# A change to a kernel

A Trainium2 kernel in raw Bass. Each change is traced through the code before it is run; then its result is given, and at the end why.

## The inputs

The reference program's inputs, by name, type and shape:

~~~text
x: float32 [6250, 64]
src: int32 [100000]
dst: int32 [100000]
edge_attr_32: float32 [100000, 32]
edge_type_2: int32 [100000]
L0_gnn_relation_emb: float32 [2, 64]
L0_gnn_att_w: float32 [128, 1]
L0_gnn_att_b: float32 [1]
L0_gnn_W_w: float32 [64, 64]
L0_gnn_W_b: float32 [64]
L1_gnn_ew1: float32 [160, 64]
L1_gnn_eb1: float32 [64]
L1_gnn_ew2: float32 [64, 64]
L1_gnn_eb2: float32 [64]
L1_gnn_nw1: float32 [128, 64]
L1_gnn_nb1: float32 [64]
L1_gnn_nw2: float32 [64, 64]
L1_gnn_nb2: float32 [64]
~~~

## The kernel

This version passes the check below. Parts that the changes do not touch are left out, as marked.

~~~python
import concourse.bass as bass
from concourse import mybir
from contextlib import ExitStack
f32 = mybir.dt.float32
i32 = mybir.dt.int32
bf16 = mybir.dt.bfloat16
ALU = mybir.AluOpType
ACT = mybir.ActivationFunctionType
AX = mybir.AxisListType
N = 6250
E = 100000
D = 64
A = 32
P = 128
HI = -(-N // P)
TG = 16
GE = TG * P
EG = -(-E // GE)
EJ = EG * TG
TAIL = (E - (EG - 1) * GE) // TG
WIN = 2 * P
NB = HI + 1
B2 = 3 * NB // 4
ST = 832
SG = ST // TG
SS = ST + TG
FULL = E // P
R = D + A + 4
KEY, DST, TYP0, TYP1 = range(D + A, R)
TT = 7
C7 = 7
NC = HI // C7
W = D + 1
SLOTS = TG
L1B = 7
RANK_STEPS = 8
SPLIT_STEPS = 4
EPS = 1e-05
# ... lines 39 to 41 left out
def bass_gnn_two_layers(nc, x, src, dst, attr, etype, rel, att_w, att_b, WT, W_b,
                        ew1, eb1, ew2, eb2, nw1, nb1, nw2, nb2, out):
    sorted_rec = nc.dram_tensor("sorted_rec", (P * SS, R), f32, kind="Internal").ap()
    q_table = nc.dram_tensor("q_table", (HI * P, D), f32, kind="Internal").ap()
    tile_dram = nc.dram_tensor("tile_dram", (2, TT * P), i32, kind="Internal").ap()
# ... lines 47 to 49 left out
    with ctx:
        def sb(name, shape, dt=f32):
            return ctx.enter_context(nc.sbuf_tensor(name, shape, dt))
        def sem(name):
            return ctx.enter_context(nc.semaphore(name))
        def sems(name, n):
            return [sem(f"{name}{k}") for k in range(n)]
        def merged(ap):
            return ap.rearrange("p a b -> p (a b)")
# ... lines 59 to 75 left out
        count = sb("count", [P, NB])
# ... lines 77 to 83 left out
        before = sb("before", [P, NB])
# ... lines 85 to 110 left out
        ident = sb("ident", [P, P])
        ident_h = sb("ident_h", [P, P], bf16)
        hot_all = sb("hot_all", [P, 2, TG * P])
        hot = [hot_all[:, s, :].rearrange("p (t e) -> p t e", e=P) for s in range(2)]
        win_hot = [hot_all[:, s, :].bitcast(bf16).rearrange("p (w e) -> p w e", w=2) for s in range(2)]
        both = [sb(f"both{s}", [P, TG, 2 * D]) for s in range(2)]
        zeros = sb("zeros", [P, 512], bf16)
        zero_rec = sb("zero_rec", [P, 1, R])
        acc0 = sb("acc0", [P, HI + SLOTS, 2 * D])
        junk_dve, junk_act, hi_h = (merged(acc0[:, 8 * n:8 * n + 4, :]).bitcast(bf16)[:, 0:EJ] for n in range(3))
        xs = sb("xs", [P, HI, D])
        att = sb("att", [P, 2, HI])
# ... lines 123 to 128 left out
        W65 = sb("W65", [W, D])
        Eab = sb("Eab", [W, 2 * D])
        ec_blk = sb("ec_blk", [P, 4, D])
        ew2_65 = sb("ew2_65", [W, D])
        na65 = sb("na65", [W, D])
        nb64 = sb("nb64", [D, D])
        nw2_65 = sb("nw2_65", [W, D])
        eps = sb("eps", [P, 1])
        x1 = sb("x1", [P, HI, W])
        x1T = early[0:W, :]
        ptab = sb("ptab", [P, HI, D])
        acc1 = sb("acc1", [P, HI + 3 * L1B, W])
        aggr = [sb(f"aggr{s}", [P, C7, W]) for s in range(2)]
        part = [hot_all[:, 0, r * C7 * D:(r + 1) * C7 * D].rearrange("p (h d) -> p h d", d=D) for r in range(2)]
        tmp, th = (merged(both[s][:, 0:4, :])[:, 0:C7 * D].rearrange("p (h d) -> p h d", d=D) for s in range(2))
        mean = sb("mean", [P, C7])
        var = sb("var", [P, HI])
        dev = sb("dev", [P, HI])
        rstd = sb("rstd", [P, HI])
        srec1 = [merged(rec[s][:, :, :])[:, 0:TG * (A + 4)].rearrange("p (t r) -> p t r", r=A + 4) for s in range(2)]
        qrow = [merged(both[s][:, 0:8, :]).rearrange("p (t d) -> p t d", d=D) for s in range(2)]
        pre = [merged(both[s][:, 8:16, :]).rearrange("p (t d) -> p t d", d=D) for s in range(2)]
        attrT = [acc0[:, 8 * s:8 * s + 4, :] for s in range(2)]
        hrow = [merged(acc0[:, 16 + 10 * s:16 + 10 * s + 9, :])[:, 0:TG * W].rearrange("p (t w) -> p t w", w=W) for s in range(2)]
        hotT = acc0[:, 36:52, :]
        q_out = merged(acc0[:, 40:65, :])[:, 0:HI * D].rearrange("p (h d) -> p h d", d=D)
        agT = hot_all[0:D, 0, 0:C7 * P]
        hidT = hot_all[0:W, 0, P * 8:P * 8 + C7 * P]
        hT = hot_all[0:W, 1, 0:C7 * P]
        nT = hT
        psum = ctx.enter_context(nc.psum_tensor("psum", [P, 8, 512], f32))
        banks = psum[:, :, :].rearrange("p b n -> p (b n)")
        win_T = [banks[:, 1024 * s:1024 * (s + 1)].bitcast(bf16) for s in range(2)]
        CW = C7 * P
        pair = lambda b: banks[:, 512 * b:512 * b + CW]
# ... lines 164 to 194 left out
        agg_step = sem("agg_step")
        n_agg = sem("n_agg")
        n_T1 = sem("n_T1")
        n_T1c = sem("n_T1c")
        n_lin = sem("n_lin")
        n_th = sem("n_th")
        n_step = sem("n_step")
        n_dev = sem("n_dev")
        n_x1 = sem("n_x1")
        n_T2 = sem("n_T2")
        n_T2c = sem("n_T2c")
        n_pq = sem("n_pq")
        n_p = sem("n_p")
        n_q = sem("n_q")
# ... lines 209 to 229 left out
        f_hidc = sem("f_hidc")
        f_out = sem("f_out")
        f_step = sem("f_step")
        f_dev = sem("f_dev")
        f_ready = sem("f_ready")
        stored = sem("stored")
        at = {}
        block = ctx.enter_context(nc.Block())
        def zero_last_tiles(eng, start, stop, done):
            eng.wait_ge(prep, at["ends"])
            eng.wait_ge(tail_zeroed, 16)
            ends = [eng.alloc_register(f"end{k}") for k in range(C7)]
            with eng.Fori(start, stop) as i:
                eng.load(ends, ends_i[0:1, bass.ts(i, C7)])
                for k in range(C7):
                    end = eng.snap(ends[k], min_val=0, max_val=ST - 1)
                    eng.dma_start(by_tile[:, bass.ds(end, 1), :], zero_rec[:, :, :]).then_inc(done, 16)
        @block.vector
        def _(dve):
            def chain(semaphore, start=0):
                n = [0]
                def step(ins):
                    n[0] += 1
                    ins.then_inc(semaphore, 1)
                    dve.wait_ge(semaphore, start + n[0])
                return step, n
# ... lines 256 to 310 left out
                def rstep(ins):
                    m[0] += 1
                    ins.then_inc(rank_step, 1)
                    dve.wait_ge(rank_step, g * RANK_STEPS + m[0])
# ... lines 315 to 328 left out
            def window_matrices(g, s, n_slot):
                dve.wait_ge(dstT_done, g + 1)
                if n_slot is not None:
                    dve.wait_ge(x_rows_done, g - 1)
                for w in range(2):
                    ins = dve.tensor_scalar(win_hot[s][:, w, :], win_T[s], iota_w[:, w:w + 1], None, ALU.is_equal)
                ins.then_inc(win_hot_ready, 1)
            def split_window(g, s, n_slot):
                m = [0]
                def sstep(ins):
                    m[0] += 1
                    ins.then_inc(split_step, 1)
                    dve.wait_ge(split_step, g * SPLIT_STEPS + m[0])
# ... lines 342 to 348 left out
            def indices(g, s, n_slot):
                if n_slot is not None:
                    dve.wait_ge(x_gathered[s], 16 * TG * n_slot)
                dve.tensor_copy(gidx[s][:, :], meta[:, bass.ts(g, TG), 1]).then_inc(xidx_ready, 1)
            def places(fast):
                def group(g, s, n_slot):
                    if fast:
                        window_matrices(g, s, n_slot)
                        split_window(g, s, n_slot)
                    else:
                        indices(g, s, n_slot)
                    rank(g, s, n_slot)
# ... lines 361 to 391 left out
            at["att"] = n[0]
            dve.memset(acc0[:, :, :], 0.0).then_inc(added0, 1)
            for s in range(2):
                dve.memset(aggr[s][:, :, D:W], 1.0)
# ... lines 396 to 398 left out
            def hot_matrix(s, key):
                return dve.tensor_tensor(hot[s][:, :, :], iota_bc, key.unsqueeze(2).to_broadcast([P, TG, P]), ALU.is_equal)
            def edges0(g, s, n_slot, first):
                dve.wait_ge(srec0_in[s], 16 * n_slot)
                if not first:
                    dve.wait_ge(sums0, g - 1)
                hot_matrix(s, rec[s][:, :, KEY]).then_inc(hot0_ready, 1)
            def add0(g, s):
                h0 = dve.value_load(tile_hi[0:1, bass.ds(g * TG, 1)], min_val=0, max_val=HI - 1)
                dve.wait_ge(sums0, g + 1)
                dve.wait_ge(added0, g + 1)
                view = merged(acc0[:, :, :])[:, bass.ds(h0 * (2 * D), SLOTS * 2 * D)]
                dve.tensor_tensor(view, banks[:, 2048 * s:2048 * s + SLOTS * 2 * D], view, ALU.add).then_inc(added0, 1)
            dve.wait_ge(table_in, 32)
            for s in range(2):
# ... lines 414 to 417 left out
                    add0(2 * i + s - 2, s)
            for s in range(2):
                add0(SG - 2 + s, s)
            def centre(rstep, rows, target, hs):
                rstep(dve.tensor_reduce(mean[:, :], rows, AX.X, ALU.add))
                rstep(dve.tensor_scalar(mean[:, :], mean[:, :], 1.0 / D, None, ALU.mult))
                rstep(dve.tensor_tensor(target, rows, mean[:, :].unsqueeze(2).to_broadcast([P, C7, D]), ALU.subtract))
                rstep(dve.tensor_tensor(tmp[:, :, :], target, target, ALU.mult))
                rstep(dve.tensor_reduce(var[:, hs], tmp[:, :, :], AX.X, ALU.add))
            step, n = chain(n_step)
            chunks = [slice(c * C7, (c + 1) * C7) for c in range(NC)]
            for c, hs in enumerate(chunks):
                dve.wait_ge(n_th, c + 1)
                step(dve.tensor_tensor(th[:, :, :], th[:, :, :], xs[:, hs, :], ALU.add))
                centre(step, th[:, :, :], x1[:, hs, 0:D], hs)
                at["th", c] = n[0] - 2
            at["var"] = n[0]
            dve.wait_ge(n_dev, 1)
            step(dve.reciprocal(rstd[:, :], dev[:, :]))
            for c in range(NC + 1):
                if c < NC:
                    hs = chunks[c]
                    dve.tensor_tensor(x1[:, hs, 0:D], x1[:, hs, 0:D], rstd[:, hs].unsqueeze(2).to_broadcast([P, C7, D]), ALU.mult).then_inc(n_x1, 1)
                if c >= 1:
                    dve.wait_ge(n_p, c)
                    dve.tensor_copy(q_out[:, chunks[c - 1], :], pair(4 + 2 * ((c - 1) % 2)).rearrange("p (h w) -> p h w", w=2 * D)[:, :, D:2 * D]).then_inc(n_q, 1)
            def edges1(g, s, n_slot, first):
                dve.wait_ge(srec1_in[s], 16 * n_slot)
                if not first:
                    dve.wait_ge(rows1_in[s], 16 * TG * (n_slot - 1))
                dve.tensor_copy(gidx[s][:, :], srec1[s][:, :, DST - D]).then_inc(idx1_ready, 1)
                if not first:
                    dve.wait_ge(sums1, g - 1)
                hot_matrix(s, srec1[s][:, :, KEY - D]).then_inc(hot1_ready, 1)
            def add_q(g, s, n_slot, first):
                dve.wait_ge(rows1_in[s], 16 * TG * n_slot)
                for q in range(4):
                    dve.wait_ge(pre_done, 4 * g + q + 1)
                    if not first:
                        dve.wait_ge(h_ready, 4 * g + q - 7)
                    dve.tensor_tensor(pre[s][:, 4 * q:4 * q + 4, :],
                                      psum[:, 6 + q % 2, 0:4 * D].rearrange("p (t d) -> p t d", d=D),
                                      qrow[s][:, 4 * q:4 * q + 4, :], ALU.add).then_inc(pre_added, 1)
            def add1(g):
                h0 = dve.value_load(tile_hi[0:1, bass.ds(g * TG, 1)], min_val=0, max_val=HI - 1)
                dve.wait_ge(sums1, g + 1)
                dve.wait_ge(added1, g + 1)
                view = merged(acc1[:, :, :])[:, bass.ds(h0 * W, 3 * L1B * W)].rearrange("p (b n) -> p b n", b=3)
                dve.tensor_tensor(view, psum[:, 0:3, 0:L1B * W], view, ALU.add).then_inc(added1, 1)
            for s in range(2):
                edges1(s, s, 1, True)
# ... lines 469 to 478 left out
                add_q(SG - 2 + s, s, SG // 2, False)
                add1(SG - 2 + s)
            step, n = chain(f_step)
            for c, hs in enumerate(chunks):
                dve.wait_ge(f_out, c + 1)
                step(dve.tensor_tensor(th[:, :, :], psum[:, 6 + c % 2, 0:C7 * D].rearrange("p (h d) -> p h d", d=D), x1[:, hs, 0:D], ALU.add))
                at["out", c] = n[0]
                centre(step, th[:, :, :], xs[:, hs, :], hs)
            at["var1"] = n[0]
            dve.wait_ge(f_dev, 1)
            step(dve.reciprocal(rstd[:, :], dev[:, :]))
            for hs in chunks:
                dve.tensor_tensor(xs[:, hs, :], xs[:, hs, :], rstd[:, hs].unsqueeze(2).to_broadcast([P, C7, D]), ALU.mult).then_inc(f_ready, 1)
        @block.sync
        def _(sp):
            sp.wait_ge(memset_done, 3)
            for a, t, done in ((src, src_i, src_loaded), (dst, dst_i, loaded), (etype, typ_i, loaded)):
                full = a[0:(EG - 1) * GE].rearrange("(g p k) -> p g k", p=P, k=TG)
                sp.dma_start(t[:, 0:EG - 1, :], full).then_inc(done, 16)
                sp.dma_start(t[0:TAIL, EG - 1, :], a[(EG - 1) * GE:E].rearrange("(p k) -> p k", k=TG)).then_inc(done, 16)
            sp.wait_ge(memset_done, 15)
            sp.wait_ge(src_loaded, 32)
            last = (HI - 1) * P
            sp.dma_start(xs[:, 0:HI - 1, :], x[0:last, :].rearrange("(h p) d -> p h d", p=P)).then_inc(node_in, 16)
            sp.dma_start(xs[0:N - last, HI - 1, :], x[last:N, :]).then_inc(node_in, 16)
            sp.dma_start(attw_b[:, :, :], att_w.rearrange("(h d) o -> o h d", h=2).to_broadcast([P, 2, D])).then_inc(node_in, 16)
            sp.dma_start(attb_b[:, :], att_b.unsqueeze(0).to_broadcast([P, 1])).then_inc(node_in, 16)
            sp.dma_start(rel_b[:, :, :], rel.unsqueeze(0).to_broadcast([P, 2, D])).then_inc(node_in, 16)
            for w, b, t in ((WT, W_b, W65[:, :]), (ew1[0:D, :], eb1, Eab[:, 0:D]), (ew2, eb2, ew2_65[:, :]),
                            (nw1[0:D, :], nb1, na65[:, :]), (nw2, nb2, nw2_65[:, :])):
                sp.dma_start(t[0:D, :], w).then_inc(node_in, 16)
                sp.dma_start(t[D:W, :], b.unsqueeze(0)).then_inc(node_in, 16)
            sp.dma_start(Eab[0:D, D:2 * D], ew1[D:2 * D, :]).then_inc(node_in, 16)
            sp.dma_start(nb64[:, :], nw1[D:2 * D, :]).then_inc(node_in, 16)
            for q in range(4):
                sp.dma_start(ec_blk[A * q:A * (q + 1), q, :], ew1[2 * D:2 * D + A, :]).then_inc(node_in, 16)
            attr_v = attr.rearrange("e a -> (e a)")
            def load_attr(g, s):
                sp.dma_start(merged(attr_in[s][:, :, :]),
                             attr_v[bass.ts(g, GE * A)].rearrange("(p n) -> p n", p=P)).then_inc(attr_loaded[s], 16)
            def load_window(g, s):
                first = sp.value_load(win_i[0:1, bass.ds(g, 1)], min_val=0, max_val=N - WIN)
                sp.dma_start(xwin[s][:, :, :], x[bass.ds(first, WIN), :].rearrange("(w p) d -> p w d", p=P)).then_inc(xwin_in[s], 16)
# ... lines 522 to 555 left out
            def load_sorted0(g, s):
                sp.dma_start(merged(rec[s][:, :, :]), by_lane[:, bass.ts(g, TG * R)]).then_inc(srec0_in[s], 16)
            def load_sorted1(g, s):
                sp.dma_start(srec1[s], by_tile[:, bass.ts(g, TG), D:R]).then_inc(srec1_in[s], 16)
# ... lines 560 to 570 left out
            for c in range(NC):
                sp.wait_ge(n_q, c + 1)
                sp.dma_start(q_table.rearrange("(h p) d -> p h d", p=P)[:, c * C7:(c + 1) * C7, :],
                             q_out[:, c * C7:(c + 1) * C7, :]).then_inc(q_stored, 16)
            with sp.Fori(1, SG // 2) as i:
                for s in range(2):
# ... lines 577 to 579 left out
            for c in range(NC):
                sp.wait_ge(f_ready, c + 1)
                rows = min(C7 * P, N - c * C7 * P)
                full = rows // P
                o = out[c * C7 * P:c * C7 * P + full * P, :].rearrange("(h p) d -> p h d", p=P)
                sp.dma_start(o, xs[:, c * C7:c * C7 + full, :]).then_inc(stored, 16)
                if rows % P:
                    sp.dma_start(out[N - rows % P:N, :], xs[0:rows % P, HI - 1, :]).then_inc(stored, 16)
            sp.wait_ge(stored, 16 * (NC + 1))
        @block.gpsimd
        def _(pool):
# ... lines 591 to 602 left out
            pool.memset(first_row[:, :], 0.0).then_inc(memset_done, 1)
            pool.memset(zeros[:, :], 0.0).then_inc(memset_done, 1)
            pool.memset(ec_blk[:, :, :], 0.0).then_inc(memset_done, 1)
            pool.memset(eps[:, :], EPS).then_inc(memset_done, 1)
            pool.memset(Eab[:, :], 0.0).then_inc(memset_done, 1)
            pool.memset(xs[:, HI - 1, :], 0.0).then_inc(memset_done, 1)
            pool.wait_ge(memset_done, 15)
            pool.memset(reset[:, :, 0:1], 0.0).then_inc(memset_done, 1)
# ... lines 611 to 620 left out
            landed = pool.alloc_register("landed")
            def gather(table, rows, index, done):
                for k in range(TG):
                    pool.indirect_dma_start(
                        out=rows[:, k, 0:D], out_offset=None, in_=table,
                        in_offset=bass.IndirectOffsetOnAxis(ap=index[:, k:k + 1], axis=0)).then_inc(done, 16)
            def scatter(s):
                for k in range(TG):
                    pool.indirect_dma_start(
                        out=sorted_rec, out_offset=bass.IndirectOffsetOnAxis(ap=place[s][:, k:k + 1], axis=0),
                        in_=rec[s][:, k, :], in_offset=None).then_inc(scattered[s], 16)
            def scatters(fast):
# ... lines 633 to 635 left out
                def one(s, first=False):
                    pool.reg_add(group, group, 1)
                    if not fast:
                        pool.wait_ge(zeroed, 16)
                        pool.wait_ge(xidx_ready, group)
                        if not first:
                            pool.wait_ge(scattered[s], used)
                        gather(x, rec[s], gidx[s], x_gathered[s])
                        pool.wait_ge(zeroed, 16)
# ... lines 645 to 672 left out
            def types0(g, s, n_slot, first):
                pool.wait_ge(srec0_in[s], 16 * n_slot)
                if not first:
                    pool.wait_ge(sums0, g - 1)
                for r, word in enumerate((TYP0, TYP1)):
                    ins = pool.tensor_tensor(both[s][:, :, r * D:(r + 1) * D], rec[s][:, :, 0:D],
                                             rec[s][:, :, word].unsqueeze(2).to_broadcast([P, TG, D]), ALU.mult)
                ins.then_inc(both0_ready, 1)
            for s in range(2):
                types0(s, s, 1, True)
            with pool.Fori(1, SG // 2) as i:
                for s in range(2):
                    types0(2 * i + s, s, i + 1, False)
            pool.wait_ge(att_ready, 1)
            pool.wait_ge(added0, SG + 1)
            for c in range(NC):
                hs = slice(c * C7, (c + 1) * C7)
                for r in range(2):
                    if c >= 1:
                        pool.wait_ge(n_agg, c)
                    pool.tensor_tensor(part[r][:, :, :], acc0[:, hs, r * D:(r + 1) * D],
                                       att[:, r, hs].unsqueeze(2).to_broadcast([P, C7, D]), ALU.mult).then_inc(agg_step, 1)
                pool.wait_ge(agg_step, 2 * c + 2)
                if c >= 2:
                    pool.wait_ge(n_T1, c - 1)
                pool.tensor_tensor(aggr[c % 2][:, :, 0:D], part[0][:, :, :], part[1][:, :, :], ALU.add).then_inc(n_agg, 1)
            pool.wait_ge(q_stored, 16 * NC)
            pool.wait_ge(sums0, SG)
            for s in range(2):
# ... lines 702 to 705 left out
            with pool.Fori(1, SG // 2) as i:
                for s in range(2):
# ... lines 708 to 710 left out
                    pool.wait_ge(idx1_ready, group)
                    pool.wait_ge(pre_added, used)
                    gather(q_table, qrow[s], gidx[s], rows1_in[s])
        @block.scalar
        def _(act):
            act.wait_ge(memset_done, 4)
            act.wait_ge(src_loaded, 32)
            act.dma_start(by_tile[:, FULL:SS, :], zero_rec[:, :, :].to_broadcast([P, SS - FULL, R])).then_inc(tail_zeroed, 16)
            act.wait_ge(prep, at["hi"])
            for k, b in enumerate(range(B2, NB)):
# ... lines 721 to 725 left out
            def make_rec(g, s, n_slot, fast):
                act.wait_ge(attr_loaded[s], 16 * (1 if n_slot is None else n_slot + 1))
                if n_slot is not None:
                    act.wait_ge(scattered[s], 16 * TG * n_slot)
                act.activation(rec[s][:, :, D:D + A], attr_in[s][:, :, :], ACT.Copy)
                ins = act.activation(rec[s][:, :, D + A:R], meta[:, bass.ts(g, TG), :], ACT.Copy)
                if fast:
                    act.wait_ge(x_rows_done, g + 1)
                    ins = act.activation(rec[s][:, :, 0:D], banks[:, 2048 + 1024 * s:3072 + 1024 * s].rearrange("p (t d) -> p t d", d=D), ACT.Copy)
                ins.then_inc(rec_ready, 1)
            def records(fast):
                make_rec(0, 0, None, fast)
                make_rec(1, 1, None, fast)
                with act.Fori(1, EG // 2) as i:
                    for s in range(2):
                        make_rec(2 * i + s, s, i, fast)
                make_rec(EG - 1, 0, EG // 2, fast)
# ... lines 743 to 746 left out
            with act.Else():
                records(False)
            act.wait_ge(att_step, at["att"])
            for r in range(2):
                ins = act.activation(att[:, r, :], xw[:, :], ACT.Sigmoid, bias=relw[:, r:r + 1])
            ins.then_inc(att_ready, 1)
            for c in range(NC + 1):
                if c >= 1:
                    act.wait_ge(n_lin, c)
                    if c >= 2:
                        act.wait_ge(n_step, at["th", c - 2])
                    act.activation(th[:, :, :], psum[:, 2 + (c - 1) % 2, 0:C7 * D].rearrange("p (h d) -> p h d", d=D), ACT.Tanh).then_inc(n_th, 1)
                if c < NC:
                    act.wait_ge(n_T1, c + 1)
                    act.activation(nT[:, :], pair(0)[0:W], ACT.Copy).then_inc(n_T1c, 1)
            act.wait_ge(n_step, at["var"])
            act.activation(dev[:, :], var[:, :], ACT.Sqrt, bias=eps[:, :], scale=1.0 / D).then_inc(n_dev, 1)
            for c in range(NC + 1):
                if c < NC:
                    act.wait_ge(n_T2, c + 1)
                    act.activation(x1T[:, c * CW:(c + 1) * CW], pair(2 * (c % 2))[0:W], ACT.Copy).then_inc(n_T2c, 1)
                if c >= 1:
                    act.wait_ge(n_pq, c)
                    act.activation(ptab[:, (c - 1) * C7:c * C7, :], pair(4 + 2 * ((c - 1) % 2)).rearrange("p (h w) -> p h w", w=2 * D)[:, :, 0:D], ACT.Copy).then_inc(n_p, 1)
            act.wait_ge(q_stored, 16 * NC)
            for s in range(2):
                act.activation(hrow[s][:, :, D:W], ones[:, 0:TG].unsqueeze(2), ACT.Copy).then_inc(ones_set, 1)
            def edge_group(g, s, n_slot, first):
                act.wait_ge(srec1_in[s], 16 * n_slot)
                if not first:
                    act.wait_ge(attrT_done, g - 1)
                act.activation(attr_in[s][:, :, :], srec1[s][:, :, 0:A], ACT.Copy).then_inc(attr_packed, 1)
                act.wait_ge(attrT_done, g + 1)
                if not first:
                    act.wait_ge(pre_done, 4 * (g - 1))
                act.activation(attrT[s], psum[:, 5, :].rearrange("p (q e) -> p q e", e=P), ACT.Copy).then_inc(attrT_copied, 1)
                for q in range(4):
                    act.wait_ge(hotT_done, 4 * g + q + 1)
                    if not (first and s == 0):
                        act.wait_ge(pre_done, 4 * g + q - 3)
                    act.activation(hotT[:, 4 * q:4 * q + 4, :], psum[:, 3 + q % 2, :].rearrange("p (t e) -> p t e", e=P), ACT.Copy).then_inc(hotT_copied, 1)
                for q in range(4):
                    act.wait_ge(pre_added, 4 * g + q + 1)
# ... lines 790 to 797 left out
            act.wait_ge(sums1, SG)
            act.activation(hidT[D:W, :], x1T[D:W, 0:CW], ACT.Copy).then_inc(ones_set, 1)
            for c in range(NC + 2):
                if 0 <= c - 2 < NC:
                    act.wait_ge(f_hid, c - 1)
                    act.activation(hidT[0:D].rearrange("p (b n) -> p b n", b=2), psum[0:D, 4:6, 0:CW // 2], ACT.Relu).then_inc(f_hidc, 1)
                if 0 <= c - 1 < NC:
                    act.wait_ge(f_ag, c)
                    act.activation(agT.rearrange("p (b n) -> p b n", b=2), psum[0:D, 2:4, 0:CW // 2], ACT.Copy).then_inc(f_agc, 1)
                if c < NC:
                    act.wait_ge(f_T, c + 1)
                    act.activation(hT, pair(0)[0:W], ACT.Copy).then_inc(f_Tc, 1)
            act.wait_ge(f_step, at["var1"])
            act.activation(dev[:, :], var[:, :], ACT.Sqrt, bias=eps[:, :], scale=1.0 / D).then_inc(f_dev, 1)
        @block.tensor
        def _(pe):
            pe.wait_ge(memset_done, MEMSETS)
            pe.wait_ge(prep, at["count"])
            pe.matmul(psum[:, 0, 0:NB], lower[:, :], count[:, :], start=True, stop=True)
            pe.matmul(psum[:, 0, 64:64 + NB], ones[:, :], count[:, :], start=True, stop=True).then_inc(sums_ready, 1)
            pe.wait_ge(prep, at["dst"])
            pe.matmul(psum[:, 1, 0:EG], first_row[:, :],
                      meta[:, :, 1].rearrange("p (g k) -> p g k", k=TG)[:, :, 0], start=True, stop=True).then_inc(sums_ready, 1)
            pe.wait_ge(prep, at["outside"])
            pe.matmul(psum[:, 2, 0:1], ones[:, :], outside[:, :], start=True, stop=True).then_inc(sums_ready, 1)
            def dst_rows(g, s, first=False):
                if not first:
                    pe.wait_ge(win_hot_ready, g - 1)
                for k in range(TG):
                    ins = pe.transpose(win_T[s][:, k * P:(k + 1) * P],
                                       in_win[:, bass.ds(g * TG + k, 1)].to_broadcast([P, P]), ident_h[:, :])
                ins.then_inc(dstT_done, 1)
            def x_rows(g, s, n_slot):
                pe.wait_ge(win_hot_ready, g + 1)
                pe.wait_ge(split_step, (g + 1) * SPLIT_STEPS)
                if n_slot is not None:
                    pe.wait_ge(rec_ready, g - 1)
                for k in range(TG):
                    for n in range(6):
                        ins = pe.matmul(banks[:, 2048 + 1024 * s + k * D:2048 + 1024 * s + (k + 1) * D],
                                        win_hot[s][:, n // 3, k * P:(k + 1) * P], xpart[s][:, n % 3, n // 3, :],
                                        start=(n == 0), stop=(n == 5))
                ins.then_inc(x_rows_done, 1)
# ... lines 841 to 857 left out
            def load_tiles(regs, table, g, top):
                pe.load(regs, table[0:1, bass.ts(g, TG)])
                return [pe.snap(r, min_val=0, max_val=top) for r in regs]
            def sums_of_group0(g, s, first):
                slots = load_tiles(slot_regs, tile_slot, g, SLOTS - 1)
                if not first:
                    pe.wait_ge(added0, g)
                for b in range(4):
                    pe.matmul(psum[:, 4 * s + b, :], zeros[:, 0:P], zeros[:, :], start=True, stop=False, skip_group_check=True)
                pe.wait_ge(hot0_ready, g + 1)
                pe.wait_ge(both0_ready, g + 1)
                for k in range(TG):
                    ins = pe.matmul(banks[:, 2048 * s:2048 * s + 2048][:, bass.ts(slots[k], 2 * D)], hot[s][:, k, :], both[s][:, k, :],
                                    start=False, stop=True, skip_group_check=True)
                ins.then_inc(sums0, 1)
# ... lines 873 to 877 left out
                    sums_of_group0(2 * i + s, s, False)
            pe.wait_ge(node_in, 16 * 21)
            pe.wait_ge(added0, SG + 1)
            for c in range(NC + 1):
                if c >= 1:
                    pe.wait_ge(n_T1c, c)
                    if c >= 3:
                        pe.wait_ge(n_th, c - 2)
                    for h in range(C7):
                        ins = pe.matmul(psum[:, 2 + (c - 1) % 2, h * D:(h + 1) * D], nT[:, h * P:(h + 1) * P], W65[:, :], start=True, stop=True)
                    ins.then_inc(n_lin, 1)
                if c < NC:
                    pe.wait_ge(n_agg, c + 1)
                    for h in range(C7):
                        ins = pe.transpose(banks[0:W, h * P:(h + 1) * P], aggr[c % 2][:, h, :], ident[:, :])
                    ins.then_inc(n_T1, 1)
            pe.wait_ge(n_th, NC)
            for c in range(NC + 1):
                if c < NC:
                    pe.wait_ge(n_x1, c + 1)
                    if c >= 2:
                        pe.wait_ge(n_T2c, c - 1)
                    for h in range(C7):
                        ins = pe.transpose(pair(2 * (c % 2))[0:W, h * P:(h + 1) * P], x1[:, c * C7 + h, :], ident[:, :])
                    ins.then_inc(n_T2, 1)
                if c >= 1:
                    pe.wait_ge(n_T2c, c)
                    if c >= 3:
                        pe.wait_ge(n_p, c - 2)
                        pe.wait_ge(n_q, c - 2)
                    for h in range(C7):
                        t = (c - 1) * C7 + h
                        ins = pe.matmul(pair(4 + 2 * ((c - 1) % 2))[:, h * P:(h + 1) * P], x1T[:, t * P:(t + 1) * P], Eab[:, :], start=True, stop=True)
                    ins.then_inc(n_pq, 1)
            pe.wait_ge(n_q, NC)
            pe.wait_ge(n_p, NC)
            ptab_w = merged(ptab[:, :, :])
            def slot_at(v):
                return v * W + (v // L1B) * (512 - L1B * W)
# ... lines 917 to 927 left out
                def transpose_hot(q):
                    if not (first and s == 0 and q < 2):
                        pe.wait_ge(hotT_copied, 4 * g + q - 1)
                    for k in range(4):
                        ins = pe.transpose(psum[:, 3 + q % 2, k * P:(k + 1) * P], hot[s][:, 4 * q + k, :], ident[:, :])
                    ins.then_inc(hotT_done, 1)
                def values(q):
                    if q == 0:
                        pe.wait_ge(attrT_copied, g + 1)
                    if not (first and s == 0 and q < 2):
                        pe.wait_ge(pre_added, 4 * g + q - 1)
                    bank = psum[:, 6 + q % 2, 0:4 * D]
                    pe.matmul(bank, attrT[s][:, q, :], merged(ec_blk[:, :, :]), start=True, stop=False, skip_group_check=True)
                    pe.wait_ge(hotT_copied, 4 * g + q + 1)
                    for k in range(4):
                        ins = pe.matmul(bank[:, k * D:(k + 1) * D], hotT[:, 4 * q + k, :],
                                        ptab_w[:, bass.ts(his[4 * q + k], D)], start=False, stop=True, skip_group_check=True)
                    ins.then_inc(pre_done, 1)
# ... lines 946 to 971 left out
            H = CW // 2
# ... lines 973 to 1004 left out
MEMSETS = 21
_INS = ["x", "src", "dst", "edge_attr_32", "edge_type_2", "L0_gnn_relation_emb", "L0_gnn_att_w", "L0_gnn_att_b",
        "L0_gnn_W_wT", "L0_gnn_W_b", "L1_gnn_ew1", "L1_gnn_eb1", "L1_gnn_ew2", "L1_gnn_eb2", "L1_gnn_nw1",
        "L1_gnn_nb1", "L1_gnn_nw2", "L1_gnn_nb2"]
def kernel(**inputs):
# ... lines 1010 to 1015 left out
    for name in _INS:
        a = np.ascontiguousarray(inputs[name])
        arrays[f"in_{name}"] = a
        args.append(nc.dram_tensor(f"in_{name}", a.shape, mybir.dt.from_np(a.dtype), kind="ExternalInput").ap())
    out = nc.dram_tensor("out_nodes", (N, D), f32, kind="ExternalOutput").ap()
# ... lines 1021 to 1024 left out
~~~

## The check

Each version is built for the chip and then run in the instruction-level simulator with its race detector on. The run must end, and the outputs must be finite and agree with the reference within bounds. A version can fail by a data race, a semaphore race, a deadlock, NaN or inf, wrong values, a read of memory that it has not written, or a refusal by the build. The simulator fills memory that was never written with NaN and refuses most reads of bytes that still belong to an earlier tile.

## Change 1, to the kernel above

~~~diff
--- before.py
+++ after.py
@@ -133,29 +133,29 @@
         na65 = sb("na65", [W, D])
         nb64 = sb("nb64", [D, D])
         nw2_65 = sb("nw2_65", [W, D])
-        eps = sb("eps", [P, 1])
         x1 = sb("x1", [P, HI, W])
         x1T = early[0:W, :]
         ptab = sb("ptab", [P, HI, D])
         acc1 = sb("acc1", [P, HI + 3 * L1B, W])
         aggr = [sb(f"aggr{s}", [P, C7, W]) for s in range(2)]
         part = [hot_all[:, 0, r * C7 * D:(r + 1) * C7 * D].rearrange("p (h d) -> p h d", d=D) for r in range(2)]
-        tmp, th = (merged(both[s][:, 0:4, :])[:, 0:C7 * D].rearrange("p (h d) -> p h d", d=D) for s in range(2))
+        th = [merged(both[s][:, 0:4, :])[:, 0:C7 * D].rearrange("p (h d) -> p h d", d=D) for s in range(2)]
+        tmp = merged(both[0][:, 4:8, :])[:, 0:C7 * D].rearrange("p (h d) -> p h d", d=D)
         mean = sb("mean", [P, C7])
-        var = sb("var", [P, HI])
-        dev = sb("dev", [P, HI])
-        rstd = sb("rstd", [P, HI])
+        var = [sb(f"var{s}", [P, C7]) for s in range(2)]
+        power = sb("power", [P, C7])
+        rstd = [sb(f"rstd{s}", [P, C7]) for s in range(2)]
         srec1 = [merged(rec[s][:, :, :])[:, 0:TG * (A + 4)].rearrange("p (t r) -> p t r", r=A + 4) for s in range(2)]
         qrow = [merged(both[s][:, 0:8, :]).rearrange("p (t d) -> p t d", d=D) for s in range(2)]
         pre = [merged(both[s][:, 8:16, :]).rearrange("p (t d) -> p t d", d=D) for s in range(2)]
         attrT = [acc0[:, 8 * s:8 * s + 4, :] for s in range(2)]
         hrow = [merged(acc0[:, 16 + 10 * s:16 + 10 * s + 9, :])[:, 0:TG * W].rearrange("p (t w) -> p t w", w=W) for s in range(2)]
         hotT = acc0[:, 36:52, :]
-        q_out = merged(acc0[:, 40:65, :])[:, 0:HI * D].rearrange("p (h d) -> p h d", d=D)
+        q_out = merged(acc0[:, 0:25, :])[:, 0:HI * D].rearrange("p (h d) -> p h d", d=D)
         agT = hot_all[0:D, 0, 0:C7 * P]
         hidT = hot_all[0:W, 0, P * 8:P * 8 + C7 * P]
         hT = hot_all[0:W, 1, 0:C7 * P]
-        nT = hT
+        nT = [hT, hot_all[0:W, 1, 8 * P:8 * P + C7 * P]]
         psum = ctx.enter_context(nc.psum_tensor("psum", [P, 8, 512], f32))
         banks = psum[:, :, :].rearrange("p b n -> p (b n)")
         win_T = [banks[:, 1024 * s:1024 * (s + 1)].bitcast(bf16) for s in range(2)]
@@ -199,7 +199,7 @@
         n_lin = sem("n_lin")
         n_th = sem("n_th")
         n_step = sem("n_step")
-        n_dev = sem("n_dev")
+        n_rstd = sem("n_rstd")
         n_x1 = sem("n_x1")
         n_T2 = sem("n_T2")
         n_T2c = sem("n_T2c")
@@ -230,7 +230,7 @@
         f_hidc = sem("f_hidc")
         f_out = sem("f_out")
         f_step = sem("f_step")
-        f_dev = sem("f_dev")
+        f_rstd = sem("f_rstd")
         f_ready = sem("f_ready")
         stored = sem("stored")
         at = {}
@@ -418,29 +418,30 @@
                     add0(2 * i + s - 2, s)
             for s in range(2):
                 add0(SG - 2 + s, s)
-            def centre(rstep, rows, target, hs):
-                rstep(dve.tensor_reduce(mean[:, :], rows, AX.X, ALU.add))
-                rstep(dve.tensor_scalar(mean[:, :], mean[:, :], 1.0 / D, None, ALU.mult))
-                rstep(dve.tensor_tensor(target, rows, mean[:, :].unsqueeze(2).to_broadcast([P, C7, D]), ALU.subtract))
-                rstep(dve.tensor_tensor(tmp[:, :, :], target, target, ALU.mult))
-                rstep(dve.tensor_reduce(var[:, hs], tmp[:, :, :], AX.X, ALU.add))
+            def centre(nstep, rows, target, b):
+                nstep(dve.tensor_reduce(mean[:, :], rows, AX.X, ALU.add))
+                nstep(dve.tensor_scalar(mean[:, :], mean[:, :], 1.0 / D, None, ALU.mult))
+                nstep(dve.tensor_tensor(target, rows, mean[:, :].unsqueeze(2).to_broadcast([P, C7, D]), ALU.subtract))
+                nstep(dve.tensor_tensor(tmp[:, :, :], target, target, ALU.mult))
+                nstep(dve.tensor_reduce(var[b][:, :], tmp[:, :, :], AX.X, ALU.add))
+                nstep(dve.tensor_scalar(var[b][:, :], var[b][:, :], 1.0 / D, EPS, ALU.mult, ALU.add))
+            def scale(target, b):
+                return dve.tensor_tensor(target, target, rstd[b][:, :].unsqueeze(2).to_broadcast([P, C7, D]), ALU.mult)
             step, n = chain(n_step)
             chunks = [slice(c * C7, (c + 1) * C7) for c in range(NC)]
-            for c, hs in enumerate(chunks):
-                dve.wait_ge(n_th, c + 1)
-                step(dve.tensor_tensor(th[:, :, :], th[:, :, :], xs[:, hs, :], ALU.add))
-                centre(step, th[:, :, :], x1[:, hs, 0:D], hs)
-                at["th", c] = n[0] - 2
-            at["var"] = n[0]
-            dve.wait_ge(n_dev, 1)
-            step(dve.reciprocal(rstd[:, :], dev[:, :]))
-            for c in range(NC + 1):
+            for c in range(NC + 2):
                 if c < NC:
-                    hs = chunks[c]
-                    dve.tensor_tensor(x1[:, hs, 0:D], x1[:, hs, 0:D], rstd[:, hs].unsqueeze(2).to_broadcast([P, C7, D]), ALU.mult).then_inc(n_x1, 1)
-                if c >= 1:
-                    dve.wait_ge(n_p, c)
-                    dve.tensor_copy(q_out[:, chunks[c - 1], :], pair(4 + 2 * ((c - 1) % 2)).rearrange("p (h w) -> p h w", w=2 * D)[:, :, D:2 * D]).then_inc(n_q, 1)
+                    rows = th[c % 2][:, :, :]
+                    dve.wait_ge(n_th, c + 1)
+                    step(dve.tensor_tensor(rows, rows, xs[:, chunks[c], :], ALU.add))
+                    centre(step, rows, x1[:, chunks[c], 0:D], c % 2)
+                    at["var", c] = n[0]
+                if 1 <= c <= NC:
+                    dve.wait_ge(n_rstd, c)
+                    scale(x1[:, chunks[c - 1], 0:D], (c - 1) % 2).then_inc(n_x1, 1)
+                if c >= 2:
+                    dve.wait_ge(n_p, c - 1)
+                    dve.tensor_copy(q_out[:, chunks[c - 2], :], pair(4).rearrange("p (h w) -> p h w", w=2 * D)[:, :, D:2 * D]).then_inc(n_q, 1)
             def edges1(g, s, n_slot, first):
                 dve.wait_ge(srec1_in[s], 16 * n_slot)
                 if not first:
@@ -479,16 +480,17 @@
                 add_q(SG - 2 + s, s, SG // 2, False)
                 add1(SG - 2 + s)
             step, n = chain(f_step)
-            for c, hs in enumerate(chunks):
-                dve.wait_ge(f_out, c + 1)
-                step(dve.tensor_tensor(th[:, :, :], psum[:, 6 + c % 2, 0:C7 * D].rearrange("p (h d) -> p h d", d=D), x1[:, hs, 0:D], ALU.add))
-                at["out", c] = n[0]
-                centre(step, th[:, :, :], xs[:, hs, :], hs)
-            at["var1"] = n[0]
-            dve.wait_ge(f_dev, 1)
-            step(dve.reciprocal(rstd[:, :], dev[:, :]))
-            for hs in chunks:
-                dve.tensor_tensor(xs[:, hs, :], xs[:, hs, :], rstd[:, hs].unsqueeze(2).to_broadcast([P, C7, D]), ALU.mult).then_inc(f_ready, 1)
+            for c in range(NC + 1):
+                if c < NC:
+                    rows = th[0][:, :, :]
+                    dve.wait_ge(f_out, c + 1)
+                    step(dve.tensor_tensor(rows, psum[:, 6 + c % 2, 0:C7 * D].rearrange("p (h d) -> p h d", d=D), x1[:, chunks[c], 0:D], ALU.add))
+                    at["out", c] = n[0]
+                    centre(step, rows, xs[:, chunks[c], :], c % 2)
+                    at["var1", c] = n[0]
+                if c >= 1:
+                    dve.wait_ge(f_rstd, c)
+                    scale(xs[:, chunks[c - 1], :], (c - 1) % 2).then_inc(f_ready, 1)
         @block.sync
         def _(sp):
             sp.wait_ge(memset_done, 3)
@@ -603,7 +605,7 @@
             pool.memset(first_row[:, :], 0.0).then_inc(memset_done, 1)
             pool.memset(zeros[:, :], 0.0).then_inc(memset_done, 1)
             pool.memset(ec_blk[:, :, :], 0.0).then_inc(memset_done, 1)
-            pool.memset(eps[:, :], EPS).then_inc(memset_done, 1)
+            pool.memset(power[:, :], -0.5).then_inc(memset_done, 1)
             pool.memset(Eab[:, :], 0.0).then_inc(memset_done, 1)
             pool.memset(xs[:, HI - 1, :], 0.0).then_inc(memset_done, 1)
             pool.wait_ge(memset_done, 15)
@@ -683,19 +685,27 @@
             with pool.Fori(1, SG // 2) as i:
                 for s in range(2):
                     types0(2 * i + s, s, i + 1, False)
+            def roots(c, ready, count, used, done):
+                pool.wait_ge(ready, count)
+                if c >= 2:
+                    pool.wait_ge(used, c - 1)
+                pool.tensor_tensor(rstd[c % 2][:, :], var[c % 2][:, :], power[:, :], ALU.pow).then_inc(done, 1)
             pool.wait_ge(att_ready, 1)
             pool.wait_ge(added0, SG + 1)
-            for c in range(NC):
-                hs = slice(c * C7, (c + 1) * C7)
-                for r in range(2):
-                    if c >= 1:
-                        pool.wait_ge(n_agg, c)
-                    pool.tensor_tensor(part[r][:, :, :], acc0[:, hs, r * D:(r + 1) * D],
-                                       att[:, r, hs].unsqueeze(2).to_broadcast([P, C7, D]), ALU.mult).then_inc(agg_step, 1)
-                pool.wait_ge(agg_step, 2 * c + 2)
-                if c >= 2:
-                    pool.wait_ge(n_T1, c - 1)
-                pool.tensor_tensor(aggr[c % 2][:, :, 0:D], part[0][:, :, :], part[1][:, :, :], ALU.add).then_inc(n_agg, 1)
+            for c in range(NC + 3):
+                if c < NC:
+                    hs = slice(c * C7, (c + 1) * C7)
+                    for r in range(2):
+                        if c >= 1:
+                            pool.wait_ge(n_agg, c)
+                        pool.tensor_tensor(part[r][:, :, :], acc0[:, hs, r * D:(r + 1) * D],
+                                           att[:, r, hs].unsqueeze(2).to_broadcast([P, C7, D]), ALU.mult).then_inc(agg_step, 1)
+                    pool.wait_ge(agg_step, 2 * c + 2)
+                    if c >= 2:
+                        pool.wait_ge(n_T1, c - 1)
+                    pool.tensor_tensor(aggr[c % 2][:, :, 0:D], part[0][:, :, :], part[1][:, :, :], ALU.add).then_inc(n_agg, 1)
+                if c >= 3:
+                    roots(c - 3, n_step, at["var", c - 3], n_x1, n_rstd)
             pool.wait_ge(q_stored, 16 * NC)
             pool.wait_ge(sums0, SG)
             for s in range(2):
@@ -711,6 +721,8 @@
                     pool.wait_ge(idx1_ready, group)
                     pool.wait_ge(pre_added, used)
                     gather(q_table, qrow[s], gidx[s], rows1_in[s])
+            for c in range(NC):
+                roots(c, f_step, at["var1", c], f_ready, f_rstd)
         @block.scalar
         def _(act):
             act.wait_ge(memset_done, 4)
@@ -750,24 +762,26 @@
             for r in range(2):
                 ins = act.activation(att[:, r, :], xw[:, :], ACT.Sigmoid, bias=relw[:, r:r + 1])
             ins.then_inc(att_ready, 1)
-            for c in range(NC + 1):
-                if c >= 1:
-                    act.wait_ge(n_lin, c)
-                    if c >= 2:
-                        act.wait_ge(n_step, at["th", c - 2])
-                    act.activation(th[:, :, :], psum[:, 2 + (c - 1) % 2, 0:C7 * D].rearrange("p (h d) -> p h d", d=D), ACT.Tanh).then_inc(n_th, 1)
+            for c in range(NC + 3):
                 if c < NC:
                     act.wait_ge(n_T1, c + 1)
-                    act.activation(nT[:, :], pair(0)[0:W], ACT.Copy).then_inc(n_T1c, 1)
-            act.wait_ge(n_step, at["var"])
-            act.activation(dev[:, :], var[:, :], ACT.Sqrt, bias=eps[:, :], scale=1.0 / D).then_inc(n_dev, 1)
-            for c in range(NC + 1):
-                if c < NC:
-                    act.wait_ge(n_T2, c + 1)
-                    act.activation(x1T[:, c * CW:(c + 1) * CW], pair(2 * (c % 2))[0:W], ACT.Copy).then_inc(n_T2c, 1)
-                if c >= 1:
-                    act.wait_ge(n_pq, c)
-                    act.activation(ptab[:, (c - 1) * C7:c * C7, :], pair(4 + 2 * ((c - 1) % 2)).rearrange("p (h w) -> p h w", w=2 * D)[:, :, 0:D], ACT.Copy).then_inc(n_p, 1)
+                    if c >= 2:
+                        act.wait_ge(n_lin, c - 1)
+                    act.activation(nT[c % 2], pair(0)[0:W], ACT.Copy).then_inc(n_T1c, 1)
+                if 0 <= c - 1 < NC:
+                    k = c - 1
+                    act.wait_ge(n_lin, k + 1)
+                    if k >= 2:
+                        act.wait_ge(n_step, at["var", k - 2])
+                    act.activation(th[k % 2][:, :, :], psum[:, 6 + k % 2, 0:C7 * D].rearrange("p (h d) -> p h d", d=D), ACT.Tanh).then_inc(n_th, 1)
+                if 0 <= c - 2 < NC:
+                    k = c - 2
+                    act.wait_ge(n_T2, k + 1)
+                    act.activation(x1T[:, k * CW:(k + 1) * CW], pair(2)[0:W], ACT.Copy).then_inc(n_T2c, 1)
+                if 0 <= c - 3 < NC:
+                    k = c - 3
+                    act.wait_ge(n_pq, k + 1)
+                    act.activation(ptab[:, k * C7:(k + 1) * C7, :], pair(4).rearrange("p (h w) -> p h w", w=2 * D)[:, :, 0:D], ACT.Copy).then_inc(n_p, 1)
             act.wait_ge(q_stored, 16 * NC)
             for s in range(2):
                 act.activation(hrow[s][:, :, D:W], ones[:, 0:TG].unsqueeze(2), ACT.Copy).then_inc(ones_set, 1)
@@ -807,8 +821,6 @@
                 if c < NC:
                     act.wait_ge(f_T, c + 1)
                     act.activation(hT, pair(0)[0:W], ACT.Copy).then_inc(f_Tc, 1)
-            act.wait_ge(f_step, at["var1"])
-            act.activation(dev[:, :], var[:, :], ACT.Sqrt, bias=eps[:, :], scale=1.0 / D).then_inc(f_dev, 1)
         @block.tensor
         def _(pe):
             pe.wait_ge(memset_done, MEMSETS)
@@ -878,37 +890,39 @@
                     sums_of_group0(2 * i + s, s, False)
             pe.wait_ge(node_in, 16 * 21)
             pe.wait_ge(added0, SG + 1)
-            for c in range(NC + 1):
-                if c >= 1:
-                    pe.wait_ge(n_T1c, c)
-                    if c >= 3:
-                        pe.wait_ge(n_th, c - 2)
-                    for h in range(C7):
-                        ins = pe.matmul(psum[:, 2 + (c - 1) % 2, h * D:(h + 1) * D], nT[:, h * P:(h + 1) * P], W65[:, :], start=True, stop=True)
-                    ins.then_inc(n_lin, 1)
+            for c in range(NC + 3):
                 if c < NC:
                     pe.wait_ge(n_agg, c + 1)
+                    if c >= 1:
+                        pe.wait_ge(n_T1c, c)
                     for h in range(C7):
                         ins = pe.transpose(banks[0:W, h * P:(h + 1) * P], aggr[c % 2][:, h, :], ident[:, :])
                     ins.then_inc(n_T1, 1)
-            pe.wait_ge(n_th, NC)
-            for c in range(NC + 1):
+                if 0 <= c - 3 < NC:
+                    k = c - 3
+                    pe.wait_ge(n_T2c, k + 1)
+                    if k >= 1:
+                        pe.wait_ge(n_p, k)
+                        pe.wait_ge(n_q, k)
+                    for h in range(C7):
+                        t = k * C7 + h
+                        ins = pe.matmul(pair(4)[:, h * P:(h + 1) * P], x1T[:, t * P:(t + 1) * P], Eab[:, :], start=True, stop=True)
+                    ins.then_inc(n_pq, 1)
                 if c < NC:
-                    pe.wait_ge(n_x1, c + 1)
+                    pe.wait_ge(n_T1c, c + 1)
                     if c >= 2:
-                        pe.wait_ge(n_T2c, c - 1)
+                        pe.wait_ge(n_th, c - 1)
                     for h in range(C7):
-                        ins = pe.transpose(pair(2 * (c % 2))[0:W, h * P:(h + 1) * P], x1[:, c * C7 + h, :], ident[:, :])
+                        ins = pe.matmul(psum[:, 6 + c % 2, h * D:(h + 1) * D], nT[c % 2][:, h * P:(h + 1) * P], W65[:, :], start=True, stop=True)
+                    ins.then_inc(n_lin, 1)
+                if 0 <= c - 2 < NC:
+                    k = c - 2
+                    pe.wait_ge(n_x1, k + 1)
+                    if k >= 1:
+                        pe.wait_ge(n_T2c, k)
+                    for h in range(C7):
+                        ins = pe.transpose(pair(2)[0:W, h * P:(h + 1) * P], x1[:, k * C7 + h, :], ident[:, :])
                     ins.then_inc(n_T2, 1)
-                if c >= 1:
-                    pe.wait_ge(n_T2c, c)
-                    if c >= 3:
-                        pe.wait_ge(n_p, c - 2)
-                        pe.wait_ge(n_q, c - 2)
-                    for h in range(C7):
-                        t = (c - 1) * C7 + h
-                        ins = pe.matmul(pair(4 + 2 * ((c - 1) % 2))[:, h * P:(h + 1) * P], x1T[:, t * P:(t + 1) * P], Eab[:, :], start=True, stop=True)
-                    ins.then_inc(n_pq, 1)
             pe.wait_ge(n_q, NC)
             pe.wait_ge(n_p, NC)
             ptab_w = merged(ptab[:, :, :])
~~~

### Trace

1. Hunks in order.
 - Buffers: `eps`, `dev` go. `th` becomes two slots, `both[0]` and `both[1]` tiles 0:4; `tmp` moves to `both[0]` tiles 4:8. `var` and `rstd` become pairs of [128, 7]; `power` is new. `q_out` moves from `acc0` rows 40:65 to 0:25. `nT` gains a second slot at `hot_all[0:W, 1, 1024:1920]`.
 - Semaphores: `n_dev`, `f_dev` become `n_rstd`, `f_rstd`.
 - DVE: `centre` adds a scale-and-EPS step; the node loop is a pipeline of NC+2 trips; the final loop has NC+1.
 - Pool: memset of `power` replaces that of `eps`; `roots` is added to both phases.
 - Act and PE: node loops run NC+3 trips on banks 0-1 (T1), 6/7 (linear), 2-3 (T2), 4-5 (pq). Both Sqrt activations go.

2. Sizes. N=6250 gives HI=49, NC=7, CW=896. `th` and `tmp` need 448 floats of 512. `q_out` needs 3136 of 25*128=3200. The second `nT` ends at 1920 of 2048. The three statistics buffers of 49 floats plus `eps` are replaced by smaller ones, so space shrinks.

3. Does the builder accept `pool.tensor_tensor(rstd[c % 2][:, :], var[c % 2][:, :], power[:, :], ALU.pow)`? All three operands are SBUF f32 [128, 7], and GpSimd touches no PSUM here. The Trainium skill does not say whether pow is in this engine's elementwise set. That remains a residual risk, with no printed line against it.

4. Who writes `power` before its first read? The pool memset counts in `memset_done` in place of the `eps` memset, so the total 21 holds. PE waits `MEMSETS`, and pool's `added0 >= SG+1` descends from PE's `sums0`, so the memset is complete. The bases are var/64 + 1e-05, positive, with exponent -0.5: finite, and equal to the old sqrt and reciprocal up to rounding.

5. Deadlock in the node phase, first trips.
 - PE trip 0 does T1(0), then lin(0) after `n_T1c` 1. Trip 1 does the same for chunk 1. Trip 2 does T1(2), needing `n_agg` 3; pool trip 2 needs only `n_T1` 1.
 - lin(2) needs `n_T1c` 3 and `n_th` 1; act trip 1 gave tanh(0), and act trip 2 copies `nT` after `n_lin` 1.
 - T2(0) needs `n_x1` 1, which is DVE trip 1. DVE first needs `n_th` 2 (act trip 2, after `n_lin` 2), then `n_rstd` 1 from pool trip 3.
 - Pool trip 3 does agg 3 first, needing `n_T1` 2, already met; then roots(0) needs `n_step` 7, finished in DVE trip 0. The chain opens.

6. Trips 3 and 4. PE trip 3: T1(3), pq(0) after `n_T2c` 1 (act trip 2), lin(3) after `n_T1c` 4 and `n_th` 2, T2(1) after `n_x1` 2. DVE trip 2 needs `n_th` 3 from act trip 3, which needs `n_lin` 3 and `n_step` 7; then `n_rstd` 2 from pool trip 4, whose agg 4 needs `n_T1` 3. DVE's q(0) then needs `n_p` 1: act's ptab(0) follows its x1T(1), released by T2(1), whose `n_x1` 2 comes before q(0) in DVE order. PE trip 4's pq(1) waits `n_p` 1 and `n_q` 1, both reachable without any trip-4 PE work. No cycle.

7. Last trips. DVE trip 6 needs `n_th` 7 (act trip 7, after lin(6) of PE trip 6). scale(6) in DVE trip 7 needs `n_rstd` 7 from pool trip 9, `n_step` 49, which DVE trip 6 reached. T2(6) is PE trip 8, pq(6) PE trip 9, ptab(6) act trip 9, q(6) DVE trip 8. All final counts of the semaphores raised once per chunk are 7.

8. PSUM reuse. T1(c) is held by `pe.wait_ge(n_T1c, c)`, so the copy of c-1 is out. lin(c) writes bank 6+c%2 after `n_th` c-1, that is tanh(c-2). T2(k) waits `n_T2c` k; pq(k) waits `n_p` k and `n_q` k. Could act and DVE read banks 4-5 together? The skill's PSUM page says two engines' reads on one bank collide too. DVE's `dve.wait_ge(n_p, c - 1)` puts q(c-2) after ptab(c-2), and the next pq waits `n_q`, so the next ptab read follows it. Closed.

9. SBUF pairs. `nT[c % 2]` is rewritten after `n_lin` c-1, i.e. lin(c-2). `th[k % 2]` is rewritten after `n_step` at `var,k-2`, past the last read of those rows. `aggr` still has `n_T1` c-1.
 - `var[c % 2]`: does DVE overwrite it while pool reads chunk c-2? DVE trip c-1 waited `n_rstd` c-1, which is roots(c-2). Ordered.
 - `rstd[c % 2]`: roots(c) waits `n_x1` c-1, so scale(c-2) has finished.
 - `mean`, `tmp`, and the in-place EPS step are each followed by a wait on the chain semaphore, as the DVE read-after-write rule requires. scale(c-1) reads `x1` written by a waited subtract.

10. Does `q_out` in rows 0:25 destroy `acc0` that pool has yet to aggregate? q(k) covers floats 448k to 448k+447, inside aggregate chunk k//2 (896 floats each). q(6) reaches 3135, chunk 3. Its write follows n_p k+1, back through pq, T2, scale, tanh, lin, T1(k) to `n_agg` k+1, which pool issues after `agg_step` 2k+2. Chunk k//2 <= k was read. `q_out` now lies under `attrT` and `hrow[0]`; act's `act.wait_ge(q_stored, 16 * NC)` precedes their writers.

11. First use of the aliased bytes. `th`, `tmp` lie in `both`, `nT` in `hot_all`; PE's last group reads precede T1(0) in PE order, and DVE waited `sums0` in `add0`. Later `hot_matrix` overwrites `nT`, after q(6), which follows all lin trips. Gathers into `qrow` wait `q_stored`. `x1T` is written earlier than before, over `early`, whose definition is left out; its writes follow `n_agg`, hence `att_ready` and `added0` SG+1.

12. Final phase. Per chunk `f_step` gains 7: out at 7c+1, var1 at 7c+7. DVE trip c runs centre(c), then waits `f_rstd` c: roots(c-1), which needs 7c and `f_ready` c-2. roots(c) follows scale(c-2). `var[c % 2]` is covered by `f_rstd` c-1 one trip earlier. Pool reaches these after its gathers, which do not wait on the final phase. `th[0]` is only DVE's. Sync's `f_ready` c+1 counts still match, seven in all. PE's uses of `at["out", c]` are left out, but the key and meaning survive.

13. Removed waits. `n_step at["th"]` is replaced by `var,k-2`; `pe.wait_ge(n_th, NC)` guarded banks 2-3, now no longer shared with lin. `n_dev` is replaced by `n_rstd` in data order. Each increment stream comes from one engine.

14. Weighing. No fault found. The riskiest new access is DVE's q write into rows pool aggregates, closed by `dve.wait_ge(n_p, c - 1)` through `n_agg`. The residual doubts are pow on GpSimd and hidden users of removed names. The forecast is a pass.

Verdict before the run: it passes the check (chance of passing: 85 in 100).

### Result

The version passed the check.

## Why change 1 passed

A near version failed with a data race:

~~~text
RaceCondition: Single-core race (core 0)
WRITE(acc0) without proper synchronization with prior op READ(acc0) which is Pool instruction #946, but this WRITE is only synchronized with Pool instructions through #945.
Prior Instruction I-2624 :  PL TensorTensor wait:S[n_agg]>=5 out=[dt.float32@hot_all_set:[[4096, 128], [1, 448]]] in=[dt.float32@acc0_set+4480:[[8320, 128], [128, 7], [1, 64]], dt.float32@att_set+35:[[98, 128], [1, 7], [0, 64]]] op=AluOpType.mult  update:S[agg_step]++1
Current Instruction I-812 : DVE TensorCopy wait:S[n_p]>=1 out=[dt.float32@acc0_set+5120:[[8320, 128], [1, 448]]] in=[dt.float32@psum_set+2112:[[4096, 128], [128, 7], [1, 64]]]  update:S[n_q]++1
~~~

From that version to this one:

~~~diff
--- before.py
+++ after.py
@@ -152,5 +152,5 @@
         hrow = [merged(acc0[:, 16 + 10 * s:16 + 10 * s + 9, :])[:, 0:TG * W].rearrange("p (t w) -> p t w", w=W) for s in range(2)]
         hotT = acc0[:, 36:52, :]
-        q_out = merged(acc0[:, 40:65, :])[:, 0:HI * D].rearrange("p (h d) -> p h d", d=D)
+        q_out = merged(acc0[:, 0:25, :])[:, 0:HI * D].rearrange("p (h d) -> p h d", d=D)
         agT = hot_all[0:D, 0, 0:C7 * P]
         hidT = hot_all[0:W, 0, P * 8:P * 8 + C7 * P]
~~~

The riskiest edit places the q copies inside the loop in which Pool still aggregates `acc0`. Pool reads 896 floats per chunk. `q_out` now starts at row 0, so `q_out[:, chunks[c - 2], :]` for chunk k covers floats 448k to 448k+447, inside aggregate chunk k//2, never later than k. The line `dve.wait_ge(n_p, c - 1)` leads back through pq, T2, scale, tanh, lin and T1 to `n_agg` k+1, which Pool issues after `pool.wait_ge(agg_step, 2 * c + 2)` for chunk k. Both reads of that chunk are finished.

The near version had `acc0[:, 40:65, :]`. There q(0) begins at 5120 and covers 5120 to 5567. The message shows that write waiting only `n_p` 1, against Pool's chunk 5 read from 4480 (`n_agg` 5), whose sixth row starts at 5120. DVE had waited `n_rstd` 2 in the same trip, so Pool was ordered through `roots(1)`, likely #945; chunk 5 comes after it. Only the base row differs.

In the kernel before, rows 40:65 were safe because `dve.wait_ge(n_dev, 1)` came after `at["var"]`, when all seven chunks had been aggregated. The rule comes from the code and the message: an overwrite must be ordered after the reads of those bytes. A chip run is not run.

The trace in hindsight. The forecast was right. Step 10 decided it: it compared each 448-float q write with the 896-float aggregate chunk beneath it and followed the waits back to `n_agg` k+1. The pass settles the doubt of step 3 for the build and simulator: `ALU.pow` on Pool was accepted and gave values within bounds. Step 11 on `early`, whose definition is left out, and step 12 on PE's uses of `at["out", c]` rested on left-out lines; the pass raised no fault in either.

To carry over. When two phases are merged into one pipeline and an output buffer aliases an input still being consumed, compare the byte range of each write with the chunks the waits prove already read; the base offset alone can decide it.
